# A change to a kernel

A Trainium2 kernel in Tile for eight cores. Each change is traced through the code before it is run; then its result is given, and at the end why.

## The inputs

From the reference program:

~~~python
kernel_name = 'mk_recurrent_d1_jaxref_r4_5c8bf4'
~~~

The reference program's inputs, by name, type and shape, before any split over the cores:

~~~text
L0_attn_x: bfloat16 [8, 512, 256]
L0_attn_W1q: bfloat16 [256, 256]
L0_attn_b1q: bfloat16 [256]
L0_attn_W2q: bfloat16 [256, 256]
L0_attn_b2q: bfloat16 [256]
L0_attn_W1k: bfloat16 [256, 256]
L0_attn_b1k: bfloat16 [256]
L0_attn_W2k: bfloat16 [256, 256]
L0_attn_b2k: bfloat16 [256]
L0_attn_W1v: bfloat16 [256, 256]
L0_attn_b1v: bfloat16 [256]
L0_attn_W2v: bfloat16 [256, 256]
L0_attn_b2v: bfloat16 [256]
L0_attn_ln_w: bfloat16 [256]
L0_attn_ln_b: bfloat16 [256]
L0_ffn_W1: bfloat16 [1024, 256]
L0_ffn_b1: bfloat16 [1024]
L0_ffn_W2: bfloat16 [256, 1024]
L0_ffn_b2: bfloat16 [256]
~~~

## The kernel

This version passes the check below.

~~~python
import concourse.bass as bass
from concourse import mybir
from concourse.libnrt import (
    PhysicalAddress,
    get_dma_mask_from_physical,
    logical_to_physical_core_id,
)
BF = mybir.dt.bfloat16
F32 = mybir.dt.float32
ACTF = mybir.ActivationFunctionType
ALU = mybir.AluOpType
AX = mybir.AxisListType
ENG = mybir.EngineType
P = 128
ALL = [list(range(8))]
SCALE = float(1.0 / (256.0 * 512.0) ** 0.5)
CHIP = ("core_a", "core_b", "hbm")
DIE = ("core_b", "hbm")
def input_shard_spec():
    return {
        "L0_attn_x": (CHIP, None, None),
        "L0_ffn_W1": (DIE, None),
        "L0_ffn_W2": (None, DIE),
        "L0_ffn_b1": (DIE,),
    }
def kernel(tc, ins, outs):
    nc = tc.nc
    out = outs[0]
    x = ins["L0_attn_x"]
    with (
        tc.sbuf_pool(name="const", bufs=1) as const,
        tc.sbuf_pool(name="work", bufs=2) as work,
        tc.psum_pool(name="ps", bufs=6) as psum,
        tc.psum_pool(name="pst", bufs=2) as psumt,
    ):
        def tile(shape, dt, name):
            return const.tile(shape, dt, name=name)
        xs = tile([P, 4, 256], BF, "xs")
        wsh = tile([P, 2, 2, 256], BF, "wsh")
        W1 = {n: tile([P, 2, 256], BF, f"w1{n}") for n in "qkv"}
        W2 = {n: tile([P, 2, 256], BF, f"w2{n}") for n in "qkv"}
        browA = tile([8, P], BF, "browA")
        browB = tile([4, P], BF, "browB")
        b2vr = tile([1, 256], BF, "b2vr")
        b2r = tile([1, 256], BF, "b2r")
        lnw = tile([P, 256], BF, "lnw")
        lnb = tile([P, 256], BF, "lnb")
        every = tile([1, 4, 2], F32, "every")
        wall = tile([P, 4, 2, 514], BF, "wall")
        recv = [tile([P, 8, 256], BF, f"recv{t}") for t in range(4)]
        def row(key, r):
            return ins[key].rearrange("(k p) -> k p", p=P) if r else ins[key].rearrange("(o c) -> o c", o=1)
        def wld(key):
            return ins[key].rearrange("(k p) c -> p k c", p=P)
        with (
            tc.collective(replica_groups=ALL, shared_outs=[every[:], wall[:]] + [r[:] for r in recv], sems=6) as cc,
            tc.manual_schedule(engines={ENG.PE, ENG.DVE, ENG.Activation, ENG.SP}),
        ):
            def spread(at, sem, one):
                for arm in tc.SwitchCoreId([ENG.Pool], n=256):
                    base = arm.logical - arm.logical % 8
                    rank = arm.logical % 8
                    par = arm.node_id_4 & 1
                    mates = [r for r in range(rank - rank % 4, rank - rank % 4 + 4) if r != rank]
                    phys = {r: logical_to_physical_core_id(base + r, par, trn_type="TRN2") for r in mates + [rank]}
                    emask = 0xFFFF
                    for r in mates:
                        emask &= get_dma_mask_from_physical(phys[rank], phys[r])
                    dsts = []
                    for r in mates:
                        pa = PhysicalAddress.from_phys(phys[r], node_id=arm.node_id_4)
                        dsts.append(bass.Dst(at((rank - r) % 4), rid=pa.rid, pnc=pa.pnc, write_sem=sem.sem))
                    if one:
                        emask &= -emask
                    cc.remote_dma_fused([bass.RemoteDMATransfer(dma_engine_mask=emask, src=bass.Src(at(0)), dsts=dsts)])
            xr = x[0].rearrange("(t p) c -> p t c", p=P)
            nc.sync.dma_start(out=xs[:, 0:2, :], in_=xr[:, 0:2, :])
            nc.scalar.dma_start(out=xs[:, 2:4, :], in_=xr[:, 2:4, :])
            nc.sync.dma_start(out=wsh[:, 0], in_=wld("L0_ffn_W1"))
            nc.scalar.dma_start(out=wsh[:, 1], in_=wld("L0_ffn_W2"))
            nc.scalar.preload_act_table(ACTF.Gelu)
            nc.sync.dma_start(out=W1["q"][:], in_=wld("L0_attn_W1q"))
            for i, n in enumerate("qkv"):
                nc.sync.dma_start(out=browA[2 * i : 2 * i + 2, :], in_=row(f"L0_attn_b1{n}", 1))
            nc.sync.dma_start(out=W1["k"][:], in_=wld("L0_attn_W1k"))
            nc.sync.dma_start(out=browA[6:8, :], in_=row("L0_ffn_b1", 1))
            nc.sync.dma_start(out=W1["v"][:], in_=wld("L0_attn_W1v"))
            nc.sync.dma_start(out=W2["q"][:], in_=wld("L0_attn_W2q"))
            nc.sync.dma_start(out=browB[0:2, :], in_=row("L0_attn_b2q", 1))
            nc.sync.dma_start(out=W2["k"][:], in_=wld("L0_attn_W2k"))
            nc.sync.dma_start(out=browB[2:4, :], in_=row("L0_attn_b2k", 1))
            nc.sync.dma_start(out=W2["v"][:], in_=wld("L0_attn_W2v"))
            nc.sync.dma_start(out=b2vr[:], in_=row("L0_attn_b2v", 0))
            nc.sync.dma_start(out=lnw[:], in_=row("L0_attn_ln_w", 0).broadcast_to([P, 256]))
            nc.sync.dma_start(out=lnb[:], in_=row("L0_attn_ln_b", 0).broadcast_to([P, 256]))
            nc.sync.dma_start(out=b2r[:], in_=row("L0_ffn_b2", 0))
            warm = tile([P, 512], BF, "warm")
            nc.vector.memset(warm[:], 0.0)
            mhalf = tile([P, 4], F32, "mhalf")
            nc.vector.memset(mhalf[:], -0.5)
            ones = tile([P, P], F32, "ones")
            nc.vector.memset(ones[:], 1.0 / 262144.0)
            epsr = tile([1, 2], F32, "epsr")
            nc.vector.memset(epsr[:], 1e-5 * 262144.0)
            onesb = tile([1, P], BF, "onesb")
            nc.vector.memset(onesb[:], 1.0)
            onec = tile([P, 1], F32, "onec")
            nc.vector.memset(onec[:], 1.0)
            ident = tile([P, P], BF, "ident")
            nc.gpsimd.memset(ident[:], 1.0)
            nc.gpsimd.affine_select(out=ident[:], in_=ident[:], compare_op=ALU.is_equal, fill=0.0, base=0, pattern=[[-1, P]], channel_multiplier=1)
            mask = tile([P, P], F32, "mask")
            nc.gpsimd.memset(mask[:], SCALE)
            nc.gpsimd.affine_select(out=mask[:], in_=mask[:], compare_op=ALU.is_ge, fill=0.0, base=0, pattern=[[1, P]], channel_multiplier=-1)
            def spin(n):
                for _ in range(n):
                    pw = psum.tile([P, 512], F32, name="pw", tag="ps")
                    nc.tensor.matmul(pw[:], warm[:, 0:P], warm[:], start=True, stop=True)
            st = tile([P, 4, 6], F32, "st")
            mv = tile([P, 4, 2], F32, "mv")
            ve = tile([P, 4], F32, "ve")
            rstd = tile([P, 4], F32, "rstd")
            xn = tile([P, 4, 256], BF, "xn")
            xnT = tile([P, 2, 512], BF, "xnT")
            def ln_stats(g):
                ts = (2 * g, 2 * g + 1)
                for t in ts:
                    nc.vector.bn_stats(out=st[:, t, :], in_=xs[:, t, :])
                for t in ts:
                    nc.vector.bn_aggr(out=mv[:, t, :], in_=st[:, t, :])
                sl = slice(2 * g, 2 * g + 2)
                nc.vector.tensor_scalar(out=ve[:, sl], in0=mv[:, sl, 1], scalar1=1e-5, scalar2=None, op0=ALU.add)
                nc.gpsimd.tensor_tensor(out=rstd[:, sl], in0=ve[:, sl], in1=mhalf[:, sl], op=ALU.pow)
            def ln_norm(g):
                for t in (2 * g, 2 * g + 1):
                    nc.vector.tensor_scalar(out=xn[:, t, :], in0=xs[:, t, :], scalar1=mv[:, t, 0:1], scalar2=rstd[:, t : t + 1], op0=ALU.subtract, op1=ALU.mult)
                pt = psumt.tile([P, 2, 2, P], BF, name="ptx", tag="pt")
                for t in range(2):
                    for k in range(2):
                        nc.tensor.transpose(pt[:, k, t, :], xn[:, 2 * g + t, k * P : (k + 1) * P], ident[:])
                (nc.vector.tensor_copy if g == 0 else nc.scalar.copy)(
                    xnT[:, :, g * 256 : (g + 1) * 256], pt[:].rearrange("p k t c -> p k (t c)")
                )
            spin(9)
            ln_stats(0)
            asum = tile([P, 2], F32, "asum")
            junk = tile([P, 512], BF, "junk")
            for i in range(2):
                nc.scalar.activation(out=junk[:], in_=wsh[:, i].rearrange("p a b -> p (a b)"), func=ACTF.Abs, accum_out=asum[:, i : i + 1])
            pg = psumt.tile([1, 2], F32, name="pg", tag="pt")
            nc.tensor.matmul(pg[:], onec[:], asum[:], start=True, stop=True)
            ptw = psumt.tile([P, 2, 512], BF, name="ptw", tag="pt")
            for b in range(2):
                for k in range(2):
                    nc.tensor.transpose(ptw[:, b, k * P : (k + 1) * P], wsh[:, 0, b, k * P : (k + 1) * P], ident[:])
                for k in range(2):
                    nc.tensor.transpose(ptw[:, b, 256 + k * P : 256 + (k + 1) * P], wsh[:, 1, k, b * P : (b + 1) * P], ident[:])
            wT = tile([P, 2, 512], BF, "wT")
            nc.scalar.copy(wT[:], ptw[:])
            nc.vector.tensor_copy(every[:, 0, :], pg[:])
            spread(lambda sl: every[0:1, sl, :], cc.sems[0], True)
            ln_stats(1)
            ln_norm(0)
            pbA = psumt.tile([P, 8], BF, name="pbA", tag="pt")
            nc.tensor.transpose(pbA[:], browA[:], ident[:8, :8])
            bA = tile([P, 8], F32, "bA")
            h = {n: tile([P, 2, 512], BF, f"h{n}") for n in "qkv"}
            hp = {}
            def layer1(g):
                for n in "qkv":
                    for m in range(2):
                        if g == 0:
                            hp[n, m] = psum.tile([P, 512], F32, name="ps", tag="ps")
                        for k in range(2):
                            nc.tensor.matmul(hp[n, m][:, g * 256 : (g + 1) * 256], W1[n][:, k, m * P : (m + 1) * P], xnT[:, k, g * 256 : (g + 1) * 256], start=k == 0, stop=k == 1)
            layer1(0)
            ln_norm(1)
            nc.vector.tensor_copy(bA[:], pbA[:])
            nc.vector.tensor_copy(wall[:, 0, :, 512], pbA[:, 6:8])
            nc.vector.memset(wall[:, 0, :, 513], 0.0)
            cc.wait_inc(cc.sems[0], 3, acquire=[every[:]])
            pgs = psumt.tile([P, 2], F32, name="pgs", tag="pt")
            for r in range(4):
                nc.tensor.matmul(pgs[:], ones[0:1, :], every[:, r, :], start=r == 0, stop=False)
            nc.tensor.matmul(pgs[:], ones[0:1, :], epsr[:], start=False, stop=True)
            gam = tile([P, 2], F32, "gam")
            nc.vector.reciprocal(out=gam[:], in_=pgs[:])
            for i in range(2):
                sl = slice(i * 256, (i + 1) * 256)
                nc.vector.tensor_scalar(out=wT[:, :, sl], in0=wT[:, :, sl], scalar1=gam[:, i : i + 1], scalar2=192.0, op0=ALU.mult, op1=ALU.add)
            nc.vector.tensor_scalar(out=wT[:], in0=wT[:], scalar1=193.0, scalar2=191.0, op0=ALU.min, op1=ALU.max)
            nc.vector.tensor_scalar(out=wall[:, 0, :, 0:512], in0=wT[:], scalar1=192.0, scalar2=None, op0=ALU.subtract)
            spread(lambda sl: wall[:, sl], cc.sems[1], False)
            layer1(1)
            for i, n in enumerate("qkv"):
                for m in range(2):
                    nc.scalar.activation(out=h[n][:, m, :], in_=hp[n, m][:], func=ACTF.Gelu, bias=bA[:, 2 * i + m : 2 * i + m + 1], scale=1.0)
            nc.scalar.preload_act_table(ACTF.Silu)
            pbB = psumt.tile([P, 4], BF, name="pbB", tag="pt")
            nc.tensor.transpose(pbB[:], browB[:], ident[:4, :4])
            bB = tile([P, 4], F32, "bB")
            nc.vector.tensor_copy(bB[:], pbB[:])
            qk = {n: tile([P, 2, 512], BF, f"{n}T") for n in "qk"}
            for i, n in enumerate("qk"):
                for m in range(2):
                    ps = psum.tile([P, 512], F32, name="ps", tag="ps")
                    for k in range(2):
                        nc.tensor.matmul(ps[:], W2[n][:, k, m * P : (m + 1) * P], h[n][:, k, :], start=k == 0, stop=k == 1)
                    nc.vector.tensor_scalar(out=qk[n][:, m, :], in0=ps[:], scalar1=bB[:, 2 * i + m : 2 * i + m + 1], scalar2=None, op0=ALU.add)
            v = tile([P, 4, 256], BF, "v")
            for g in range(2):
                ps = psum.tile([P, 2, 256], F32, name="ps", tag="ps")
                for t in range(2):
                    tt = 2 * g + t
                    nc.tensor.matmul(ps[:, t, :], onesb[:], b2vr[:], start=True, stop=False)
                    for k in range(2):
                        nc.tensor.matmul(ps[:, t, :], h["v"][:, k, tt * P : (tt + 1) * P], W2["v"][:, k, :], start=False, stop=k == 1)
                (nc.vector.tensor_copy if g == 0 else nc.scalar.copy)(v[:, 2 * g : 2 * g + 2, :], ps[:])
            sT = tile([P, 4, 512], BF, "sT")
            for j in range(4):
                w = 512 - j * P
                ps = psum.tile([P, 512], F32, name="ps", tag="ps")
                for k in range(2):
                    nc.tensor.matmul(ps[:, :w], qk["k"][:, k, j * P : (j + 1) * P], qk["q"][:, k, j * P :], start=k == 0, stop=k == 1)
                nc.vector.tensor_tensor(out=sT[:, j, j * P : (j + 1) * P], in0=ps[:, :P], in1=mask[:], op=ALU.mult)
                if w > P:
                    nc.scalar.activation(out=sT[:, j, (j + 1) * P :], in_=ps[:, P:w], func=ACTF.Copy, scale=SCALE)
            hf = tile([P, 8, 512], BF, "hf")
            def ffn1(g, on_dve):
                gs = slice(g * 256, (g + 1) * 256)
                for f in range(8):
                    ps = psum.tile([P, 256], F32, name="ps", tag="ps")
                    for k in range(2):
                        nc.tensor.matmul(ps[:], wall[:, f // 2, f % 2, k * P : (k + 1) * P], xnT[:, k, gs], start=k == 0, stop=k == 1)
                    b = wall[:, f // 2, f % 2, 512:513]
                    if f in on_dve:
                        nc.vector.tensor_scalar(out=hf[:, f, gs], in0=ps[:], scalar1=b, scalar2=0.0, op0=ALU.add, op1=ALU.max)
                    else:
                        nc.scalar.activation(out=hf[:, f, gs], in_=ps[:], func=ACTF.Relu, bias=b, scale=1.0)
            zs = {}
            def ffn2(t):
                ps = psum.tile([P, 256], F32, name="ps", tag="ps")
                nc.tensor.matmul(ps[:], onesb[:], b2r[:], start=True, stop=False)
                for f in range(8):
                    nc.tensor.matmul(ps[:], hf[:, f, t * P : (t + 1) * P], wall[:, f // 2, f % 2, 256:512], start=False, stop=f == 7)
                zs[t] = work.tile([P, 256], BF, name="gt", tag="gt")
                nc.scalar.activation(out=zs[t][:], in_=ps[:], func=ACTF.Silu)
            def final(t):
                nc.vector.tensor_tensor(out=zs[t][:], in0=zs[t][:], in1=s[:, t, :], op=ALU.mult)
                nc.vector.tensor_tensor(out=recv[t][:, 0, :], in0=zs[t][:], in1=xs[:, t, :], op=ALU.add)
            ost = tile([P, 4, 6], F32, "ost")
            omv = tile([P, 4, 2], F32, "omv")
            ove = tile([P, 4], F32, "ove")
            orstd = tile([P, 4], F32, "orstd")
            s = tile([P, 4, 256], BF, "s")
            ops = {}
            def att(i):
                ps = psum.tile([P, 256], F32, name="ps", tag="ps")
                ops[i] = ps
                for j in range(i + 1):
                    nc.tensor.matmul(ps[:], sT[:, j, i * P : (i + 1) * P], v[:, j, :], start=j == 0, stop=j == i)
            def ostats(ts):
                for i in ts:
                    nc.vector.bn_stats(out=ost[:, i, :], in_=ops[i][:])
                for i in ts:
                    nc.vector.bn_aggr(out=omv[:, i, :], in_=ost[:, i, :])
                sl = slice(ts[0], ts[-1] + 1)
                nc.vector.tensor_scalar(out=ove[:, sl], in0=omv[:, sl, 1], scalar1=1e-5, scalar2=None, op0=ALU.add)
                nc.gpsimd.tensor_tensor(out=orstd[:, sl], in0=ove[:, sl], in1=mhalf[:, sl], op=ALU.pow)
                for i in ts:
                    nc.vector.scalar_tensor_tensor(out=s[:, i, :], in0=ops[i][:], scalar=omv[:, i, 0:1], in1=lnw[:], op0=ALU.subtract, op1=ALU.mult)
            def oscale(ts):
                for i in ts:
                    nc.vector.scalar_tensor_tensor(out=s[:, i, :], in0=s[:, i, :], scalar=orstd[:, i : i + 1], in1=lnb[:], op0=ALU.mult, op1=ALU.add)
            cc.wait_inc(cc.sems[1], 48, acquire=[wall[:]])
            ffn1(0, (1, 3, 5))
            for i in range(4):
                att(i)
            ffn2(0)
            ostats((0, 1))
            ostats((2, 3))
            ffn1(1, ())
            ffn2(1)
            oscale((0, 1))
            final(0)
            final(1)
            oscale((2, 3))
            ffn2(2)
            final(2)
            ffn2(3)
            final(3)
            ov = out.rearrange("b (t p) c -> t p b c", p=P)
            for arm in tc.SwitchCoreId([ENG.Pool, ENG.SP], n=256):
                base = arm.logical - arm.logical % 8
                rank = arm.logical % 8
                par = arm.node_id_4 & 1
                phys = [logical_to_physical_core_id(base + r, par, trn_type="TRN2") for r in range(8)]
                if rank:
                    pa = PhysicalAddress.from_phys(phys[0], node_id=arm.node_id_4)
                    dmask = get_dma_mask_from_physical(phys[rank], phys[0])
                    for t in range(4):
                        cc.remote_dma(recv[t][:, rank, :], recv[t][:, 0, :], remote_sem=cc.sems[2 + t], pid=pa.pnc, routing_id=pa.rid, dma_engine_mask=dmask)
                else:
                    inc = sum(get_dma_mask_from_physical(phys[r], phys[0]).bit_count() for r in range(1, 8))
                    for t in range(4):
                        cc.wait_inc(cc.sems[2 + t], inc, acquire=[recv[t][:]])
                        nc.sync.dma_start(out=ov[t], in_=recv[t][:])
~~~

## The check

Each version is built for the chip and then run in the instruction-level simulator with its race detector on. The run must end, and the outputs must be finite and agree with the reference within bounds. A version can fail by a data race, a semaphore race, a deadlock, NaN or inf, wrong values, a read of memory that it has not written, or a refusal by the build. The simulator fills memory that was never written with NaN and refuses most reads of bytes that still belong to an earlier tile. Tile gives a tile its slot at its first write; tiles of one tag take their slots in the order in which the code first writes them, while other ready work may be reordered; a deadlock over slots is found when the kernel is built.

## Change 1, to the kernel above

~~~diff
--- before.py
+++ after.py
@@ -45,7 +45,7 @@
         b2r = tile([1, 256], BF, "b2r")
         lnw = tile([P, 256], BF, "lnw")
         lnb = tile([P, 256], BF, "lnb")
-        every = tile([1, 4, 2], F32, "every")
+        every = tile([5, 2], F32, "every")
         wall = tile([P, 4, 2, 514], BF, "wall")
         recv = [tile([P, 8, 256], BF, f"recv{t}") for t in range(4)]
         def row(key, r):
@@ -54,7 +54,7 @@
             return ins[key].rearrange("(k p) c -> p k c", p=P)
         with (
             tc.collective(replica_groups=ALL, shared_outs=[every[:], wall[:]] + [r[:] for r in recv], sems=6) as cc,
-            tc.manual_schedule(engines={ENG.PE, ENG.DVE, ENG.Activation, ENG.SP}),
+            tc.manual_schedule(engines={ENG.PE, ENG.DVE, ENG.Activation, ENG.SP, ENG.Pool}),
         ):
             def spread(at, sem, one):
                 for arm in tc.SwitchCoreId([ENG.Pool], n=256):
@@ -72,7 +72,11 @@
                         dsts.append(bass.Dst(at((rank - r) % 4), rid=pa.rid, pnc=pa.pnc, write_sem=sem.sem))
                     if one:
                         emask &= -emask
-                    cc.remote_dma_fused([bass.RemoteDMATransfer(dma_engine_mask=emask, src=bass.Src(at(0)), dsts=dsts)])
+                        cc.remote_dma_fused([bass.RemoteDMATransfer(dma_engine_mask=emask, src=bass.Src(at(0)), dsts=dsts)])
+                    else:
+                        for r in mates:
+                            pa = PhysicalAddress.from_phys(phys[r], node_id=arm.node_id_4)
+                            cc.remote_dma(at((rank - r) % 4), at(0), remote_sem=sem, pid=pa.pnc, routing_id=pa.rid, dma_engine_mask=emask)
             xr = x[0].rearrange("(t p) c -> p t c", p=P)
             nc.sync.dma_start(out=xs[:, 0:2, :], in_=xr[:, 0:2, :])
             nc.scalar.dma_start(out=xs[:, 2:4, :], in_=xr[:, 2:4, :])
@@ -100,8 +104,7 @@
             nc.vector.memset(mhalf[:], -0.5)
             ones = tile([P, P], F32, "ones")
             nc.vector.memset(ones[:], 1.0 / 262144.0)
-            epsr = tile([1, 2], F32, "epsr")
-            nc.vector.memset(epsr[:], 1e-5 * 262144.0)
+            nc.vector.memset(every[:], 1e-5 * 262144.0)
             onesb = tile([1, P], BF, "onesb")
             nc.vector.memset(onesb[:], 1.0)
             onec = tile([P, 1], F32, "onec")
@@ -122,15 +125,17 @@
             rstd = tile([P, 4], F32, "rstd")
             xn = tile([P, 4, 256], BF, "xn")
             xnT = tile([P, 2, 512], BF, "xnT")
-            def ln_stats(g):
+            def ln_stats(g, part=None):
                 ts = (2 * g, 2 * g + 1)
-                for t in ts:
-                    nc.vector.bn_stats(out=st[:, t, :], in_=xs[:, t, :])
-                for t in ts:
-                    nc.vector.bn_aggr(out=mv[:, t, :], in_=st[:, t, :])
                 sl = slice(2 * g, 2 * g + 2)
-                nc.vector.tensor_scalar(out=ve[:, sl], in0=mv[:, sl, 1], scalar1=1e-5, scalar2=None, op0=ALU.add)
-                nc.gpsimd.tensor_tensor(out=rstd[:, sl], in0=ve[:, sl], in1=mhalf[:, sl], op=ALU.pow)
+                if part != 1:
+                    for t in ts:
+                        nc.vector.bn_stats(out=st[:, t, :], in_=xs[:, t, :])
+                    for t in ts:
+                        nc.vector.bn_aggr(out=mv[:, t, :], in_=st[:, t, :])
+                    nc.vector.tensor_scalar(out=ve[:, sl], in0=mv[:, sl, 1], scalar1=1e-5, scalar2=None, op0=ALU.add)
+                if part != 0:
+                    nc.gpsimd.tensor_tensor(out=rstd[:, sl], in0=ve[:, sl], in1=mhalf[:, sl], op=ALU.pow)
             def ln_norm(g):
                 for t in (2 * g, 2 * g + 1):
                     nc.vector.tensor_scalar(out=xn[:, t, :], in0=xs[:, t, :], scalar1=mv[:, t, 0:1], scalar2=rstd[:, t : t + 1], op0=ALU.subtract, op1=ALU.mult)
@@ -157,9 +162,11 @@
                     nc.tensor.transpose(ptw[:, b, 256 + k * P : 256 + (k + 1) * P], wsh[:, 1, k, b * P : (b + 1) * P], ident[:])
             wT = tile([P, 2, 512], BF, "wT")
             nc.scalar.copy(wT[:], ptw[:])
-            nc.vector.tensor_copy(every[:, 0, :], pg[:])
-            spread(lambda sl: every[0:1, sl, :], cc.sems[0], True)
-            ln_stats(1)
+            ln_stats(1, 0)
+            nc.vector.tensor_copy(every[0:1, :], pg[:])
+            spread(lambda sl: every[sl : sl + 1, :], cc.sems[0], True)
+            ln_stats(1, 1)
+            spin(6)
             ln_norm(0)
             pbA = psumt.tile([P, 8], BF, name="pbA", tag="pt")
             nc.tensor.transpose(pbA[:], browA[:], ident[:8, :8])
@@ -180,9 +187,7 @@
             nc.vector.memset(wall[:, 0, :, 513], 0.0)
             cc.wait_inc(cc.sems[0], 3, acquire=[every[:]])
             pgs = psumt.tile([P, 2], F32, name="pgs", tag="pt")
-            for r in range(4):
-                nc.tensor.matmul(pgs[:], ones[0:1, :], every[:, r, :], start=r == 0, stop=False)
-            nc.tensor.matmul(pgs[:], ones[0:1, :], epsr[:], start=False, stop=True)
+            nc.tensor.matmul(pgs[:], ones[0:5, :], every[:], start=True, stop=True)
             gam = tile([P, 2], F32, "gam")
             nc.vector.reciprocal(out=gam[:], in_=pgs[:])
             for i in range(2):
~~~

### Trace

1. The hunks, in the diff's order.
 - `every` goes from `[1, 4, 2]` F32 to `[5, 2]` F32. Slots become partitions 0 to 3, and partition 4 is new.
 - `ENG.Pool` joins `manual_schedule`.
 - `spread` keeps the fused transfer when `one` is true. Otherwise it issues one `cc.remote_dma` per mate with `emask`, touching `wall` and `sems[1]`.
 - `epsr` goes away, and `nc.vector.memset(every[:], 1e-5 * 262144.0)` takes its place.
 - `ln_stats` is split by `part` into its DVE lines and the Pool `pow`.
 - `ln_stats(1, 0)` moves ahead of the copy into `every[0:1, :]`. The spread indexes partitions, `ln_stats(1, 1)` follows it, and `spin(6)` is added on tag `ps`.
 - Five matmuls into `pgs` become one with K = 5.

2. Arithmetic of `pgs`. Previously four K = 1 products of 1/262144 with the slots were added, plus 1/262144 × 2.62144 = 1e-5. Now `ones[0:5, :]` is [5, 128] and `every[:]` is [5, 2], so the output is [128, 2]. Rows 0 to 3 hold the sums and row 4 holds 2.62144, giving the same total. Both operands start at partition 0. `start=True, stop=True` makes it a complete group. The values agree if rows 1 to 3 hold the mates' sums.

3. Operands of the new `every`. `every[0:1, :]` and `pg[:]` are both [1, 2], and DVE may read PSUM. The memset covers partitions 0 to 4 from partition 0. The spread sends `every[0:1, :]` to `every[sl : sl + 1, :]` with sl = (rank − r) % 4. For rank 0 and r = 1, 2, 3 this is 3, 2, 1; for rank 3 and r = 0, 1, 2 it is 3, 2, 1. No index reaches 4, so the eps row is never overwritten remotely. On each receiver the three senders land in three distinct rows.

4. Count on `sems[0]`. `emask &= -emask` leaves one engine, so each of three senders adds 1 and `cc.wait_inc(cc.sems[0], 3, ...)` is met exactly by all three.

5. Count on `sems[1]`. Is 48 still right after the split? The passing code used 48 for three incoming fused transfers, which is 16 per sender and implies a 16-bit `emask`. In the output gather, `inc` sums `bit_count()` per `cc.remote_dma`, so a plain remote DMA adds its mask's bit count. Each receiver now gets three transfers of 16, total 48. A partial count cannot meet 48, since all 48 increments are needed. Each destination `wall[:, sl]` is [128, 2, 514], like the source `wall[:, 0]`, and nothing rewrites slot 0 afterwards.

6. Pool in written order: memsets and selects for `ident` and `mask`, `pow` for g = 0, the first spread, `pow` for g = 1, the second spread, two `pow` in `ostats`, then the final switch. Can the first spread hold back something that it needs itself? It needs `every[0:1, :]` from DVE, which needs `pg`, which needs `asum` from ACT and `onec`. None of these needs `rstd[:, 2:4]`. On DVE, `ln_stats(1, 0)` stands before the copy and needs only `xs`. `ln_norm(1)` needs the second `pow`, which follows a send that is not waiting for a receive. The second spread needs `wall` slot 0, behind the wait on `sems[0]`; every core issues its first send before that wait can block it. No cycle appears.

7. PSUM slots. Tag `pt` has two: `pg`, `ptw`, `ptx` (g 0), `pbA`, `ptx` (g 1), `pgs`, `pbB`. `ptx` (g 0) takes the slot of `pg`, whose DVE copy precedes `ln_norm(0)`. `pbA` follows the ACT copy of `ptw`. The DVE copies of `pbA` precede `pgs`. Tag `ps` has six: the six new `pw` tiles have no readers, so `layer1(0)` can take all six slots after those matmuls. `spin` reads `warm`, set at the start. The step closes with the order unchanged.

8. `ln_stats` pieces. For g = 0, `part=None` runs both branches. For g = 1, part 0 writes `ve[:, 2:4]` and part 1 writes `rstd[:, 2:4]` from it. `ln_norm(1)` comes later. All bytes are written before their reads.

9. Writers of `every` rows 1 to 3. In the old code only mates wrote slots 1 to 3; the local core wrote slot 0. In `wall` and `recv` likewise, the local writes go only to slot 0. Now the local DVE writes all five rows with 2.62144, inside the `tc.collective` block, after its entry. What orders core A's memset before core B's write into A's row?
 - B's send waits for B's own `pg`: B's loads, B's ACT and B's PE. None of these lines reads anything from A.
 - `sems[0]` on A is incremented by the arriving writes. A waits on it only after its memset, which orders later reads and not the memset against the write.
 - A's own `every[0:1, :]` send follows A's memset, but B does not wait for A's data before sending.
 - The Trainium skill calls the engines independent processors that synchronise only through semaphores, and no printed semaphore carries A's memset to B.

 A readiness handshake belonging to the collective could exist. It would declare `every` available on entry, and the memset is traced after entry. Whether it would be placed after that memset is not shown in any printed line.

10. Timing of the same pair. The memset is early in DVE order, so the bytes will usually be right: the mates' sums arrive after loads and reductions. An ordinary run would therefore show good values, but a race detector judges ordering, and two writers of row 1 on A have no printed chain between them. Should the memset land last, `gam` would be wrong.

11. Weighing. The counts, shapes, slots, Pool order and arithmetic all close. The whole-tile memset of a shared receive buffer is left open: it is a local write to bytes that three peers write, unordered by any shown wait. A hidden ready signal issued after the memset would make it pass. The forecast is a data race on `every` rows 1 to 3.

Verdict before the run: it fails with a data race (chance of passing: 36 in 100).

### Result

The version failed with a data race.

~~~text
concourse.bass_interp.WorkerRaceCondition: Worker process crashed during simulation: 1 (exit code 1), 2 (exit code 1), 3 (exit code 1), 4 (exit code 1), 5 (exit code 1), 7 (exit code 1), 8 (exit code 1)
Worker 1 raised bass_rust.RaceCondition: Multi-core race on every_120: prior op issued by core 0, current op issued by core 3 (detected on core 0)
WRITE(every_120) without proper synchronization with prior op WRITE(every_120) which is core 0 DVE instruction #4, but this WRITE is only synchronized with core 0 DVE instructions through #0.
Prior Instruction I-158 : DVE Memset wait:S[DMAHOSTGEN0_88]>=16 out=[dt.float32@every_120_set:[[2, 5], [1, 2]]] mode=Const constant=1076348332  layer=timed_kernel
Current Instruction I-230 :  PL RemoteDMAHostgenTriggerAnt wait:S[monotonic_255]>=R[Pool_monotonic_255_cnt] out=[dt.float32@every_120_set+6:[[2, 1], [1, 2]], dt.float32@every_120_set+4:[[2, 1], [1, 2]], dt.float32@every_120_set+2:[[2, 1], [1, 2]]] in=[dt.float32@every_120_set:[[2, 1], [1, 2]]] local_sem_update=SyncUpdate(sync_type='semaphore', id=120, ant_name='DMAHOSTGEN1_88', update_mode='sem-inc', update_value=1, update_reg=None) dma_engine_masks=[1] alu_ops=[0] n_srcs=[1] n_dsts=[3] dst_core_ids=[4, 5, 6] dst_routing_ids=[0, 0, 0] dst_write_sems=[101, 101, 101] dst_write_sem_names=['collec [cut]
Prior Instruction Traceback:
File "kernel.py", line 107, in kernel
nc.vector.memset(every[:], 1e-5 * 262144.0)
Current Instruction Traceback:
File "kernel.py", line 167, in kernel
spread(lambda sl: every[sl : sl + 1, :], cc.sems[0], True)
File "kernel.py", line 75, in spread
cc.remote_dma_fused([bass.RemoteDMATransfer(dma_engine_mask=emask
~~~

## Trying a fix

Step 9 found it: I-158, core 0's DVE instruction #4 (line 107, the whole-tile memset), races with core 3's Pool send I-230 (lines 167 and 75), which is synchronized with core 0's DVE only through #0. The eps can reach `pgs` without local writes to rows 1 to 3.

~~~diff
--- before.py
+++ after.py
@@ -46,5 +46,5 @@
         lnw = tile([P, 256], BF, "lnw")
         lnb = tile([P, 256], BF, "lnb")
-        every = tile([5, 2], F32, "every")
+        every = tile([4, 2], F32, "every")
         wall = tile([P, 4, 2, 514], BF, "wall")
         recv = [tile([P, 8, 256], BF, f"recv{t}") for t in range(4)]
@@ -105,5 +105,4 @@
             ones = tile([P, P], F32, "ones")
             nc.vector.memset(ones[:], 1.0 / 262144.0)
-            nc.vector.memset(every[:], 1e-5 * 262144.0)
             onesb = tile([1, P], BF, "onesb")
             nc.vector.memset(onesb[:], 1.0)
@@ -164,5 +163,5 @@
             nc.scalar.copy(wT[:], ptw[:])
             ln_stats(1, 0)
-            nc.vector.tensor_copy(every[0:1, :], pg[:])
+            nc.vector.tensor_scalar(out=every[0:1, :], in0=pg[:], scalar1=1e-5 * 65536.0, scalar2=None, op0=ALU.add)
             spread(lambda sl: every[sl : sl + 1, :], cc.sems[0], True)
             ln_stats(1, 1)
@@ -188,5 +187,5 @@
             cc.wait_inc(cc.sems[0], 3, acquire=[every[:]])
             pgs = psumt.tile([P, 2], F32, name="pgs", tag="pt")
-            nc.tensor.matmul(pgs[:], ones[0:5, :], every[:], start=True, stop=True)
+            nc.tensor.matmul(pgs[:], ones[0:4, :], every[:], start=True, stop=True)
             gam = tile([P, 2], F32, "gam")
             nc.vector.reciprocal(out=gam[:], in_=pgs[:])
~~~

Each core now writes only row 0 and adds 0.65536 there; four rows carry 2.62144 in all, so the single matmul still adds 1e-5. Peers alone write rows 1 to 3, and the count of 3 is unchanged. The first fault could have hidden one in the later three-transfer spread of `wall` or in Pool's manual order, but the count of 48 and the order close on paper. Chance of passing: 85 in 100.

The patched version passed the check.

The run confirms the four edits together; none was tested alone, and the patched version was not run on a chip. The patch cures the fault: no local instruction writes rows 1 to 3 any more, and no wait is added. It keeps the single matmul and the split sends, but gives up the fifth row. The printed writes to `wall` and `recv` show no like slip: local ones go to slot 0.

## Why change 1 failed

A write by a peer must be ordered after the receiver's own earlier write to the same bytes. The rule comes from the message. `cc.wait_inc(cc.sems[0], 3, acquire=[every[:]])` cannot supply that order, since it holds only this core's later accesses. Before the change the eps lay in the separate tile `epsr`, and the local core wrote only slot 0, which no mate writes.

The memset stands early in the DVE stream, and each send follows loads, ACT sums and a matmul, so the bytes will usually be right, but the two run on different cores and no semaphore guarantees it: should the memset land last, `gam` would be wrong on a chip too.

The trace in hindsight. Step 9 decided it, and its main statements hold: the memset stands inside the block, and a mate's send does not wait for it.

Recounted: destination slots 3, 2, 1 for ranks 0 and 3; 3 × 1 on `sems[0]`; 3 × 16 = 48 on `sems[1]`; 1/262144 × 2.62144 = 1e-5, and in the patched version 4 × 0.65536 = 2.62144.

Step 5 rested on an inference, a mask of 16 bits behind the 48. Step 9 left open a handshake placed after the memset; the failing run showed no order that covers it. The patched version keeps the split sends, the Pool order and `spin(6)`, and it passed, so the check finds no fault in those.

To carry over. When a change makes a core initialise bytes of a `shared_outs` tile that its peers also write, check what orders the local write before theirs; a later `cc.wait_inc` does not, and a value that each core adds to its own row needs no such order.
